# A change to a kernel

A Trainium2 kernel in raw Bass. Each change is traced through the code before it is run; then its result is given, and at the end why.

## The inputs

From the reference program:

~~~python
kernel_name = 'mk_flamingo_gated_d1_seqx_r4_7d5304'
~~~

The reference program's inputs, by name, type and shape:

~~~text
x: float32 [16, 128, 256]
ctx_1024: float32 [16, 128, 256]
g_xattn: float32 [1]
g_ffn: float32 [1]
L0_xattn_Wq: float32 [256, 256]
L0_xattn_Wk: float32 [256, 256]
L0_xattn_Wv: float32 [256, 256]
L0_xattn_Wo: float32 [256, 256]
L0_xattn_bo: float32 [256]
L0_ffn_controller: float32 [256, 32, 4]
L0_ffn_f1: float32 [256, 32, 4, 32]
L0_ffn_bias: float32 [32, 4, 32]
L0_ffn_f2: float32 [32, 4, 32, 256]
~~~

## The kernel

This version passes the check below. Parts that the changes do not touch are left out, as marked.

~~~python
from contextlib import ExitStack
import concourse.bass as bass
from concourse import mybir
F32 = mybir.dt.float32
F32R = mybir.dt.float32r
I32 = mybir.dt.int32
BF16 = mybir.dt.bfloat16
ALU = mybir.AluOpType
ACT = mybir.ActivationFunctionType
AX_X = mybir.AxisListType.X
P = 128
NB = 16
E = 256
KH = E // P
H = 16
D = E // H
HC = 4
NC = H // HC
DP = 32
VP = 3 * D
NE, NS, F = 32, 4, 32
SLOTS = NE * NS
T = 32
NG = P // T
GROUPS = NB * NG
HR = 4
NG2 = NB // 2
CH = NB * NC
LT = 8
LA = 10
SLOTS_N = 4 * NB + 17
PARTS = 3
XL = ((0, 2), (2, 4), (4, 8), (8, 12), (12, 16))
TERMS = 6
SROWS = TERMS * D
TROWS = SROWS + PARTS
COPIES = TERMS * 16
STACKS = 4
CR = 4
VR = 3
PR = 4
PAIRS = NE // 2
HALF = P // 2
BIAS_SETS = 4
SENT = (0, 1, 3, 4, 6, 7, 9, 10)
KEPT = tuple(p for p in range(PAIRS) if p not in SENT)
EXPERTS = tuple(e for p in range(PAIRS) for e in
                ((SENT.index(p) // 2 + 4 * (SENT.index(p) % 2), SENT.index(p) // 2 + 4 * (SENT.index(p) % 2) + 8) if p in SENT
                 else (PAIRS + 2 * KEPT.index(p), PAIRS + 2 * KEPT.index(p) + 1)))
YR = 4
OVER = 4 * KH * E * 2 + (1 + 2 * 3) * KH * P - 4 * P
G2 = GROUPS // 2
YK = NB // 2 * 2 * E
SHUT = -3.0e38
RSTD_STAGES = 13
EPS = 1e-5
RSQRT_SEED = float(0x5F3759DF)
NEG = -(2.0 ** 100)
def build(nc, x, ctxT, wattn, gbo, ctrl, wexp, constf, out):
    with ExitStack() as ctx, ExitStack() as early, ExitStack() as routing:
        def sb(name, shape, dt=F32):
            return ctx.enter_context(nc.sbuf_tensor(name, shape, dt))
        def sb_att(name, shape, dt=F32):
            return early.enter_context(nc.sbuf_tensor(name, shape, dt))
        def sem(name):
            return ctx.enter_context(nc.semaphore(name))
        banks = ctx.enter_context(nc.psum_tensor("banks", [P, 8, 512], F32))
        bank = [banks[:, i, :] for i in range(8)]
# ... lines 69 to 93 left out
        hb = sb("hb", [P, HR, 2 * GROUPS])
        parity = sb("parity", [P, 2])
        shut = sb("shut", [P, 2])
        bm = sb("bm", [P, 2, NE])
# ... lines 98 to 124 left out
        permb = routing.enter_context(nc.sbuf_tensor("permb", [P, 2, 2, 2, HALF], F32R))
        routing.enter_context(nc.sbuf_tensor("over_others", [P, OVER], F32))
        rh = routing.enter_context(nc.sbuf_tensor("rh", [P, 4, E], F32R))
        rl = routing.enter_context(nc.sbuf_tensor("rl", [P, 4, E], F32R))
# ... lines 129 to 134 left out
        def by_group(k, b):
            return routed[:, :, :, k, :, 2 * b:2 * b + 2].rearrange("p h d s x -> p (h d) s x")
        def by_column(to):
            return to.rearrange("p (a g s) -> p a s g", a=2 * KH, g=2)
        def by_copy(t, e, c):
            if EXPERTS[e] < PAIRS:
                return t[:, e % HR, :].rearrange("p (c k x) -> p c k x", c=2, k=2)[:, c]
            return t[:, e % HR, :].rearrange("p (k c x) -> p c k x", c=2, k=2)[:, c]
        def columns(e, c):
            return bank[e % HR][:, 0:2 * GROUPS].rearrange("p (k c x) -> p c k x", c=2, k=2)[:, c]
        y_rows = nc.dram_tensor("y_rows", (HALF, GROUPS, E), F32).ap()
# ... lines 146 to 174 left out
        k_done = sem("k_done")
        kh_ready = sem("kh_ready")
        kr_ready = sem("kr_ready")
        km_ready = sem("km_ready")
        kl_ready = sem("kl_ready")
        k_stacked = [sem(f"k_stacked{i}") for i in range(STACKS)]
        q_done = sem("q_done")
        qh_ready = sem("qh_ready")
        qr_ready = sem("qr_ready")
        qm_ready = sem("qm_ready")
        ql_ready = sem("ql_ready")
        q_stacked = [sem(f"q_stacked{i}") for i in range(STACKS)]
        v_done = sem("v_done")
        v_ready = sem("v_ready")
        s_done = sem("s_done")
        max_ready = sem("max_ready")
        mask_placed = sem("mask_placed")
        np_step = sem("np_step")
        np_ready = sem("np_ready")
        nT_done = sem("nT_done")
        nT_ready = sem("nT_ready")
        rows_loaded = [sem(f"rows_loaded{i}") for i in range(2)]
        t_done = sem("t_done")
        p_ready = sem("p_ready")
        pz_ready = sem("pz_ready")
        av_done = sem("av_done")
        rsum_ready = sem("rsum_ready")
        on_ready = sem("on_ready")
        onh_ready = sem("onh_ready")
        onl_ready = sem("onl_ready")
        y_done = sem("y_done")
        xb_ready = sem("xb_ready")
        x1_ready = sem("x1_ready")
        rn_ready = sem("rn_ready")
        rh_ready = sem("rh_ready")
        rl_ready = sem("rl_ready")
        rT_done = sem("rT_done")
        rT_ready = sem("rT_ready")
        lg_done = sem("lg_done")
        lt_ready = sem("lt_ready")
        gmax_ready = sem("gmax_ready")
        perm_ready = sem("perm_ready")
        pm_done = sem("pm_done")
        pm_ready = sem("pm_ready")
        d_done = sem("d_done")
        d_kept = sem("d_kept")
        d_kept_dve = sem("d_kept_dve")
        parity_step = sem("parity_step")
        bm_ready = sem("bm_ready")
        h_done = sem("h_done")
        h_ready_act = sem("h_ready_act")
        h_ready_dve = sem("h_ready_dve")
        e_done = sem("e_done")
        y_loaded = [sem(f"y_loaded{i}") for i in range(2)]
        y_sent = [sem(f"y_sent{i}") for i in range(YR)]
        y_kept_act = sem("y_kept_act")
        y_kept_dve = sem("y_kept_dve")
        yT_done = sem("yT_done")
        ys_ready = [sem(f"ys_ready{i}") for i in range(2)]
        c_done = sem("c_done")
        yo_ready = sem("yo_ready")
        BS, BT, BO, BA, BB = bank[0:2], bank[2:4], bank[4:6], bank[6], bank[7]
        K, Q, V, WO = 0, 1, 2, 3
        block = ctx.enter_context(nc.Block())
        @block.sync
        def _(sp):
            def load_x(i):
                lo, hi = XL[i]
                sp.dma_start(xs[:, lo:hi, :], x[lo:hi].rearrange("b s e -> s b e")).then_inc(x_loaded[i], 16)
            def load_context(g):
                if g >= 2:
                    sp.wait_ge(c_ready, g - 1)
                sp.dma_start(cT[:, g % 2], ctxT[2 * g:2 * g + 2].rearrange("b p k t -> p b k t"))\
                    .then_inc(ctx_loaded[g % 2], 16)
            def stack(st, at, g, parts, i, ready, stacked):
                sp.wait_ge(ready, g + 1)
                sp.dma_start(st[at:SROWS:TERMS, g % STACKS].rearrange("p h b c -> p (h b c)"), parts[:, g % 2, i, :])\
                    .then_inc(stacked[g % STACKS], 16)
            def stack_free(g):
                if g >= STACKS:
                    sp.wait_ge(t_done, 2 * NC * (g - STACKS + 1))
            def place_max(b):
                sp.wait_ge(nT_ready, b + 1)
                sp.dma_start(qst[SROWS:TROWS, (b // 2) % STACKS, :, b % 2, :], nT[:, b % 2, :])\
                    .then_inc(rows_loaded[b % 2], 16)
            def stack_k_high(g):
                stack_free(g)
                for at in (2, 4, 5):
                    stack(kst, at, g, kp, 2, kh_ready, k_stacked)
            def stack_k_mid(g):
                for at in (1, 3):
                    stack(kst, at, g, kp, 1, km_ready, k_stacked)
            def stack_k_low(g):
                stack(kst, 0, g, kp, 0, kl_ready, k_stacked)
            def stack_q_high(g):
                stack_free(g)
                for at in (0, 3, 5):
                    stack(qst, at, g, qp, 0, qh_ready, q_stacked)
            def stack_q_mid(g):
                for at in (1, 4):
                    stack(qst, at, g, qp, 1, qm_ready, q_stacked)
            def stack_q_low(g):
                stack(qst, 2, g, qp, 2, ql_ready, q_stacked)
# ... lines 278 to 328 left out
            def send_rows(q):
                p = SENT[q]
                first = EXPERTS[2 * p]
                for t in range(2):
                    if t == 0:
                        sp.wait_ge(y_kept_act, p + 1)
                    else:
                        sp.wait_ge(y_kept_dve, p + 1)
                    for c in range(2):
# ... lines 338 to 341 left out
            def load_rows(quarter, late):
                for q in (2 * quarter, 2 * quarter + 1):
                    sp.wait_ge(y_sent[q % YR], 4 * 16 * (q // YR + 1))
                if late:
                    sp.wait_ge(e_done, PAIRS // 2)
                sp.dma_start((y0, yw)[late][HALF + quarter::4, :].rearrange("s (k x) -> s k x", k=2),
                             y_rows[quarter::4].rearrange("s (k l x) j -> s k l (x j)", k=2, l=2)[:, :, late])\
                    .then_inc(y_loaded[late], 16)
# ... lines 350 to 369 left out
        def _(pool):
# ... lines 371 to 379 left out
            def context_low(g):
                pool.wait_ge(c_high, g + 1)
                pool.tensor_tensor(cTl[:, g % CR], cT[:, g % 2], cTh[:, g % CR].bitcast(F32), ALU.subtract)\
                    .then_inc(c_ready, 1)
            def low_part(parts, i, rest, mid, g, mid_ready, ready):
                pool.wait_ge(mid_ready, g + 1)
                pool.tensor_tensor(parts[:, g % 2, i, :], rest[:, :], parts[:, g % 2, mid, :], ALU.subtract).then_inc(ready, 1)
            def weight_low(m):
                pool.wait_ge(w_high, m + 1)
                pool.tensor_tensor(wl[:, m], w[:, m], wh[:, m].bitcast(F32), ALU.subtract).then_inc(w_low[m], 1)
            def weight_low_by_dim(m):
                pool.wait_ge(w_high, 1)
                for j in range(2 * KH):
                    out, high = [t[:, m].rearrange("p k (o d h) -> p (k o) d h", o=KH, d=D)[:, j] for t in (wl, wh)]
                    last = pool.tensor_tensor(out, w[:, m].rearrange("p k (o h d) -> p (k o) d h", o=KH, d=D)[:, j],
                                              high.bitcast(F32), ALU.subtract)
                last.then_inc(w_low[m], 1)
            def bias_x(b):
                pool.wait_ge(xn_ready, b + 1)
                pool.tensor_tensor(xs[:, b, :], xs[:, b, :], bo_sb[:, :], ALU.add).then_inc(xb_ready, 1)
            def drop_above(n):
                pool.wait_ge(p_ready, n + 1)
                p = pT[:, n % PR, :].rearrange("p (j q) -> p j q", j=HC)
                pool.affine_select(p, p, [[0, HC], [1, P]], ALU.is_ge, 0.0, base=0, channel_multiplier=-1)\
                    .then_inc(pz_ready, 1)
            def split_max(b):
                m, r = nmax[:, b % 2, :], nrest[:, b % 2, :]
                pool.wait_ge(max_ready, NC * (b + 1))
                if b >= 1:
                    pool.wait_ge(nT_done, b)
                pool.tensor_copy(npart[:, 0, :], m).then_inc(np_step, 1)
                pool.wait_ge(np_step, 3 * b + 1)
                pool.tensor_tensor(r, m, npart[:, 0, :], ALU.subtract).then_inc(np_step, 1)
                pool.wait_ge(np_step, 3 * b + 2)
                pool.tensor_copy(npart[:, 1, :], r).then_inc(np_step, 1)
                pool.wait_ge(np_step, 3 * b + 3)
                pool.tensor_tensor(npart[:, 2, :], r, npart[:, 1, :], ALU.subtract).then_inc(np_ready, 1)
            def split_out(b):
                pool.wait_ge(onh_ready, b + 1)
                if b >= 2:
                    pool.wait_ge(y_done, b - 1)
                pool.tensor_tensor(onl[:, b % 2], on[:, b % 2], onh[:, b % 2].bitcast(F32), ALU.subtract)\
                    .then_inc(onl_ready, 1)
            def split_rows(b, k4):
                pool.wait_ge(rh_ready, b + 1)
                pool.tensor_tensor(rl[:, k4], xn[:, k4], rh[:, k4].bitcast(F32), ALU.subtract).then_inc(rl_ready, 1)
            def rows_high(b):
                pool.wait_ge(rn_ready, b + 1)
                if b >= 4:
                    pool.wait_ge(d_done, b - 3)
                pool.tensor_copy(rh[:, b % 4], xn[:, b % 4]).then_inc(rh_ready, 1)
            pool.wait_ge(ident_loaded, 16)
# ... lines 432 to 439 left out
            for n in range(SLOTS_N):
                s, g = n % 8, n // 8
                if n == 3 or s % 4 == 0 and 1 <= n // 4 - 1 < NB:
                    split_max(n // 4 - 1 if n > 3 else 0)
                if 0 <= n - LT < CH:
                    drop_above(n - LT)
# ... lines 446 to 457 left out
                if n == CH - 8:
                    pool.wait_ge(consts_loaded, 16)
                    pool.tensor_tensor(parity[:, :], groupmask[:, 0:2], groupmask[:, 2:4], ALU.add).then_inc(parity_step, 1)
                    pool.wait_ge(parity_step, 1)
                    pool.tensor_scalar(shut[:, :], parity[:, :], -1.0, -SHUT, ALU.add, ALU.mult).then_inc(parity_step, 1)
                    pool.wait_ge(small_loaded, 16)
                    for k in range(2):
# ... lines 465 to 478 left out
            def biases(q):
                n = NE // BIAS_SETS
                for e in range(q * n, (q + 1) * n):
                    pool.wait_ge(wx_loaded[e], 16)
                for c in range(2):
                    last = pool.tensor_scalar(bm[:, c, q * n:(q + 1) * n], wx[:, q * n:(q + 1) * n, KH * P + E],
                                              parity[:, c:c + 1], shut[:, c:c + 1], ALU.mult, ALU.add)
                last.then_inc(bm_ready, 1)
            pool.wait_ge(parity_step, 2)
            for q in range(BIAS_SETS):
                biases(q)
        @block.tensor
        def _(pe):
            def transpose_x(g, to):
                pe.wait_ge(xn_ready, 2 * g + 2)
                for b in range(2):
                    for h in range(KH):
                        o = (b * KH + h) * P
                        last = pe.transpose(to[:, o:o + P], xn[:, (2 * g + b) % 4, h * P:(h + 1) * P], ident)
                last.then_inc(xT_done, 1)
            def project(to, m, high, low, o, done=None):
                parts = [(wt[:, m, i, o * P:(o + 1) * P], src[:, :, i, :])
                         for i in range(KH) for wt, src in ((wh, high), (wh, low), (wl, high))]
                for q, (stationary, moving) in enumerate(parts):
                    last = pe.matmul(to[:, o * E:(o + 1) * E], stationary, moving,
                                     start=(q == 0), stop=(q == len(parts) - 1))
                if done is not None:
                    last.then_inc(done, 1)
            def project_k(g, o, to):
                if o == 0:
                    pe.wait_ge(c_ready, g + 1)
                project(to, K, cTh[:, g % CR], cTl[:, g % CR], o, k_done if o == KH - 1 else None)
            def project_q(g, o, to):
                if o == 0:
                    pe.wait_ge(xTh_ready, g + 1)
                    pe.wait_ge(xTl_ready, g + 1)
                project(to, Q, xTh, xTl, o, q_done if o == KH - 1 else None)
            def project_rows(to, high, low, m, done):
                parts = [(src[:, i, :], wt[:, m, i, :])
                         for i in range(KH) for src, wt in ((high, wh), (high, wl), (low, wh))]
                for q, (stationary, moving) in enumerate(parts):
                    last = pe.matmul(to[:, 0:E], stationary, moving, start=(q == 0), stop=(q == len(parts) - 1))
                last.then_inc(done, 1)
            def project_v(b):
                g = b // 2
                if b == 0:
                    pe.wait_ge(w_low[V], 1)
                pe.wait_ge(nT_ready, b + 1)
                project_rows(BB, cTh[:, g % CR, b % 2], cTl[:, g % CR, b % 2], V, v_done)
            def project_out(b):
                if b == 0:
                    pe.wait_ge(w_low[WO], 1)
                pe.wait_ge(v_ready, min(b + 4, NB))
                if b >= 1:
                    pe.wait_ge(x1_ready, b)
                pe.wait_ge(onl_ready, b + 1)
                project_rows(BB, onh[:, b % 2], onl[:, b % 2], WO, y_done)
            def heads(n):
                o, e = (n % NC) // 2, n % 2
                return n // NC, [(4 * e + j) * 2 + o for j in range(HC)]
            def scores(n):
                b, idx = heads(n)
                g = b // 2
                if n % 8 == 0:
                    pe.wait_ge(q_stacked[g % STACKS], COPIES * (g // STACKS + 1))
                    pe.wait_ge(k_stacked[g % STACKS], COPIES * (g // STACKS + 1))
                to = BS[n % 2]
                if n < 2:
                    pe.matmul(to[:, :], identb, causal, start=True, stop=False, skip_group_check=True)
                else:
                    pe.wait_ge(mask_placed, n - 1)
                for j, h in enumerate(idx):
                    last = pe.matmul(to[:, j * P:(j + 1) * P], qst[0:SROWS, g % STACKS, h, b % 2, :],
                                     kst[0:SROWS, g % STACKS, h, b % 2, :], start=False, stop=True,
                                     skip_group_check=True)
                last.then_inc(s_done, 1)
            def scores_less_max(n):
                b, idx = heads(n)
                g = b // 2
                if n % NC == 0:
                    pe.wait_ge(rows_loaded[b % 2], 16 * (b // 2 + 1))
                if n >= 2:
                    pe.wait_ge(p_ready, n - 1)
                to = BT[n % 2]
                for j, h in enumerate(idx):
                    last = pe.matmul(to[:, j * P:(j + 1) * P], kst[0:TROWS, g % STACKS, h, b % 2, :],
                                     qst[0:TROWS, g % STACKS, h, b % 2, :], start=True, stop=True)
                last.then_inc(t_done, 1)
            def spread_max(b):
                pe.wait_ge(np_ready, b + 1)
                if b >= 1:
                    pe.wait_ge(v_ready, b)
                if b >= 4:
                    pe.wait_ge(x1_ready, b - 3)
                pe.matmul(BB[0:PARTS * H, 0:P], npart[:, :, :].rearrange("p t h -> p (t h)"), identb,
                          start=True, stop=True).then_inc(nT_done, 1)
            def weigh_v(n):
                b, (o, e) = n // NC, ((n % NC) // 2, n % 2)
                if n % NC == 0:
                    pe.wait_ge(v_ready, b + 1)
                    if b >= 2:
                        pe.wait_ge(on_ready, b - 1)
                pe.wait_ge(pz_ready, n + 1)
                window = slice(D * (1 - e), D * (1 - e) + DP)
                for at, kind in ((0, "v"), (E, "ones")):
                    for j in range(HC):
                        left = va[:, b % VR, o * 8 + 4 * e + j, window] if kind == "v" else ones[:, window]
                        last = pe.matmul(BO[b % 2][j * DP:(j + 1) * DP, at + o * P:at + (o + 1) * P], left,
                                         pT[:, n % PR, j * P:(j + 1) * P], start=(e == 0 and at == 0), stop=(e == 1),
                                         tile_position=(0, j * DP), skip_group_check=True)
                last.then_inc(av_done, 1)
            BR, BL, BP = bank[0], bank[1], (bank[2], bank[7])
            BD = ((bank[3], bank[6]), (bank[4], bank[5]))
            def transpose_r(b):
                pe.wait_ge(rn_ready, b + 1)
                for h in range(KH):
                    last = pe.transpose(BR[:, h * P:(h + 1) * P], xn[:, b % 4, h * P:(h + 1) * P], ident)
                last.then_inc(rT_done, 1)
            def logits(b):
                pe.wait_ge(rT_ready, b + 1)
                if b >= 1:
                    pe.wait_ge(lt_ready, b)
                for h in range(KH):
                    last = pe.matmul(BL[:, 0:P], ctrl_sb[:, h, :], rT[:, h, :], start=(h == 0), stop=(h == KH - 1))
                last.then_inc(lg_done, 1)
            def spread(b):
                pe.wait_ge(perm_ready, b + 1)
                if b >= 2:
                    pe.wait_ge(pm_ready, b - 1)
                pe.transpose(BP[b % 2][:, 0:P], permT[:, b, :], ident).then_inc(pm_done, 1)
            def gather(b):
                k = b % 2
                pe.wait_ge(pm_ready, b + 1)
                pe.wait_ge(rl_ready, b + 1)
                if b >= 2:
                    pe.wait_ge(d_kept, b - 1)
                for h in range(KH):
                    for q, part in enumerate((rh, rl)):
                        for t in range(2):
                            rows = slice(t * HALF, (t + 1) * HALF)
                            last = pe.matmul(BD[k][t][:, h * E:(h + 1) * E], part[rows, b % 4, h * P:(h + 1) * P],
                                             permb[rows, k].rearrange("p d g s -> p (d g s)"),
                                             start=(q == 0), stop=(q == 1), tile_position=(t * HALF, 0),
                                             skip_group_check=True)
                last.then_inc(d_done, 1)
            pe.wait_ge(ident_loaded, 16)
            transpose_x(0, BB)
            pe.wait_ge(w_low[K], 1)
            for o in range(KH):
                project_k(0, o, BA)
            pe.wait_ge(w_low[Q], 1)
            for o in range(KH):
                project_q(0, o, bank[4])
            for o in range(KH):
                project_k(1, o, bank[5])
            transpose_x(1, bank[3])
            pe.wait_ge(kr_ready, 1)
            for o in range(KH):
                project_k(2, o, BA)
            pe.wait_ge(masks_ready, 3)
            pe.wait_ge(ones_ready, 2)
            pe.wait_ge(shift_stacked, 16)
            for n in range(SLOTS_N):
                s, g = n % 8, n // 8
                if 0 <= n - LT < CH:
                    if n == LT:
                        pe.wait_ge(qr_ready, 2)
                    scores_less_max(n - LT)
                if 0 <= n - LA < CH:
                    weigh_v(n - LA)
                if n < CH:
                    scores(n)
                if s % 4 == 1 and 0 <= n // 4 - 1 < NB:
                    if n == 5:
                        pe.wait_ge(xTl_ready, 1)
                    spread_max(n // 4 - 1)
                if s == 0 and 1 <= g < NG2 - 2:
                    project_k(g + 2, 1, BA)
                if s % 4 == 2 and 0 <= n // 4 - 1 < NB:
                    project_v(n // 4 - 1)
                if s == 2 and g + 2 < NG2:
                    pe.wait_ge(kr_ready, g + 3)
                    transpose_x(g + 2, BA)
                if n < KH:
                    project_q(1, n, bank[2])
                if s in (4, 5) and g + 2 < NG2:
                    project_q(g + 2, s - 4, BA)
                if s % 4 == 3 and 0 <= (n - 19) // 4 < NB:
                    project_out((n - 19) // 4)
                if s == 7 and g + 3 < NG2:
                    pe.wait_ge(qr_ready, g + 3)
                    project_k(g + 3, 0, BA)
                if n == CH + 2:
                    pe.wait_ge(max_ready, CH)
                    pe.wait_ge(ctrl_ready, 1)
                    transpose_r(0)
                if n in (CH + 4, CH + 6):
                    logits((n - CH - 4) // 2)
                    transpose_r((n - CH - 2) // 2)
                if n == CH + 10:
                    pe.wait_ge(p_ready, CH)
                    spread(0)
                if n == CH + 12:
                    logits(2)
                    transpose_r(3)
                    gather(0)
            pe.wait_ge(x1_ready, NB)
            spread(1)
            def route(b):
                if b + 2 < NB:
                    logits(b + 2)
                if b + 3 < NB:
                    transpose_r(b + 3)
                if b + 1 < NB:
                    spread(b + 1)
                gather(b)
            for b in range(1, NB):
                route(b)
            def expert_in(e):
                kind, at = int(EXPERTS[e] < PAIRS), EXPERTS[e] % PAIRS
                pe.wait_ge(wx_loaded[e], 16)
                if e >= HR:
                    if e % 2 == 0:
                        pe.wait_ge(h_ready_act, (e - HR) // 2 + 1)
                    else:
                        pe.wait_ge(h_ready_dve, (e - HR) // 2 + 1)
                for h in range(KH):
# ... lines 706 to 712 left out
            def expert_out(p):
# ... lines 714 to 718 left out
                if p in SENT:
                    for e in (2 * p, 2 * p + 1):
                        for t in range(2):
                            f = slice(t * HALF, (t + 1) * HALF)
                            last = pe.matmul(bank[4 + 2 * (p % 2) + t][:, (e % 2) * E:(e % 2 + 1) * E],
                                             hb[f, e % HR, :],
                                             wx[f, e, KH * P:KH * P + E], start=True, stop=True,
                                             tile_position=(t * HALF, 0), skip_group_check=True)
                else:
                    for e in (2 * p, 2 * p + 1):
                        for h in range(KH):
# ... lines 730 to 745 left out
            BC = bank[0:2]
            def kept(b):
                if b % 4 == 1:
                    pe.wait_ge(ys_ready[1], b // 4 + 1)
                else:
                    pe.wait_ge(ys_ready[0], b - (b + 2) // 4 + 1)
            def transpose_y(b):
                if b >= 6:
                    kept(b - 6)
                for i in range(2):
                    for h in range(KH):
                        last = pe.transpose(bank[2 + b % 6][:, i * E + h * P:i * E + (h + 1) * P],
                                            routed[:, h, 0, :, :, 2 * b + i].rearrange("p k s -> p (k s)"), ident)
                last.then_inc(yT_done, 1)
# ... lines 760 to 782 left out
        def _(act):
# ... lines 784 to 788 left out
            def context_high(g):
                act.wait_ge(ctx_loaded[g % 2], 16 * (g // 2 + 1))
                if g >= CR:
                    act.wait_ge(v_done, 2 * (g - CR + 1))
                act.activation(cTh[:, g % CR], cT[:, g % 2], ACT.Copy).then_inc(c_high, 1)
            def by_dim(t, m):
                return t[:, m].rearrange("p k (o h d) -> p (k o) d h", o=KH, d=D)
            def weight_high(m):
                act.wait_ge(w_loaded[m], 16)
                if m in (K, Q):
                    for j in range(2 * KH):
                        last = act.activation(wh[:, m].rearrange("p k (o d h) -> p (k o) d h", o=KH, d=D)[:, j],
                                              by_dim(w, m)[:, j], ACT.Copy)
                else:
                    last = act.activation(wh[:, m], w[:, m], ACT.Copy)
                last.then_inc(w_high, 1)
            def high_part(parts, i, of, g, done, stacked, ready):
                act.wait_ge(done, g + 1)
                if g >= 2:
                    act.wait_ge(stacked[(g - 2) % STACKS], COPIES * ((g - 2) // STACKS + 1))
                act.activation(parts[:, g % 2, i, :], of, ACT.Copy).then_inc(ready, 1)
            def mid_part(parts, rest, g, rest_ready, ready):
                act.wait_ge(rest_ready, g + 1)
                act.activation(parts[:, g % 2, 1, :], rest[:, :], ACT.Copy).then_inc(ready, 1)
            def k_high(g, of=BA):
                high_part(kp, 2, of, g, k_done, k_stacked, kh_ready)
            def q_high(g, of=BA):
                high_part(qp, 0, of, g, q_done, q_stacked, qh_ready)
            def k_mid(g):
                mid_part(kp, kr, g, kr_ready, km_ready)
            def q_mid(g):
                mid_part(qp, qr, g, qr_ready, qm_ready)
            def xT_high(g, of=BA):
                act.wait_ge(xT_done, g + 1)
                if g >= 1:
                    act.wait_ge(q_done, g)
                act.activation(xTh[:, :, :, :], of.rearrange("p (b k t) -> p b k t", b=2, k=KH), ACT.Copy)\
                    .then_inc(xTh_ready, 1)
            def keep_v(b):
                act.wait_ge(v_done, b + 1)
                if b == 0:
                    act.wait_ge(ones_ready, 2)
                if b >= VR:
                    act.wait_ge(av_done, NC * (b - VR + 1))
                act.activation(va[:, b % VR, :, D:2 * D], BB[:, 0:E].rearrange("p (h d) -> p h d", h=H), ACT.Copy)\
                    .then_inc(v_ready, 1)
            def exps(n):
                act.wait_ge(t_done, n + 1)
                if n >= PR:
                    act.wait_ge(av_done, n - PR + 1)
                act.activation(pT[:, n % PR, :], BT[n % 2], ACT.Exp, scale=float(D) ** -0.5).then_inc(p_ready, 1)
            def place_mask(n):
                act.wait_ge(max_ready, n - 1)
                act.activation(BS[n % 2], causal, ACT.Copy).then_inc(mask_placed, 1)
            def keep_max(b):
                act.wait_ge(nT_done, b + 1)
                if b >= 2:
                    act.wait_ge(rows_loaded[b % 2], 16 * (b // 2))
                act.activation(nT[:, b % 2, :], BB[0:PARTS * H, 0:P], ACT.Copy).then_inc(nT_ready, 1)
            def out_high(b):
                act.wait_ge(on_ready, b + 1)
                if b >= 2:
                    act.wait_ge(y_done, b - 1)
                act.activation(onh[:, b % 2], on[:, b % 2], ACT.Copy).then_inc(onh_ready, 1)
            def rows_high(b):
                act.wait_ge(rn_ready, b + 1)
                act.activation(rh[:, b % 4], xn[:, b % 4], ACT.Copy).then_inc(rh_ready, 1)
            def keep_r(b):
                act.wait_ge(rT_done, b + 1)
                act.activation(rT[:, :, :], bank[0][:, 0:E].rearrange("p (h t) -> p h t", h=KH), ACT.Copy)\
                    .then_inc(rT_ready, 1)
            def place_max(b):
                act.wait_ge(nT_ready, b + 1)
                act.dma_start(qst[SROWS:TROWS, (b // 2) % STACKS, :, b % 2, :], nT[:, b % 2, :])\
                    .then_inc(rows_loaded[b % 2], 16)
            weight_high(K)
            context_high(0)
            weight_high(Q)
            context_high(1)
            xT_high(0, BB)
            weight_high(V)
            k_high(0)
            context_high(2)
            k_mid(0)
            q_high(0, bank[4])
            q_mid(0)
            k_high(1, bank[5])
            act.wait_ge(gates_loaded, 16)
            act.activation(tg[:, :], gates_sb[:, :], ACT.Tanh).then_inc(tanh_ready, 1)
            k_mid(1)
            xT_high(1, bank[3])
            for n in range(SLOTS_N):
                s, g = n % 8, n // 8
                if 1 <= n < CH - 1:
                    place_mask(n + 1)
                if s == 3 and g + 2 < NG2:
                    xT_high(g + 2)
                if s % 4 == 3 and 0 <= n // 4 - 1 < NB:
                    keep_v(n // 4 - 1)
                if s % 4 == 3 and 0 <= n // 4 - 3 < NB:
                    out_high(n // 4 - 3)
                if 0 <= n - LT < CH:
                    exps(n - LT)
                if s % 4 == 1 and 0 <= n // 4 - 1 < NB:
                    keep_max(n // 4 - 1)
                    if n // 4 - 1 < 2:
                        place_max(n // 4 - 1)
                if s == 1 and g + 2 < NG2:
                    k_high(g + 2)
                if n == 2:
                    q_high(1, bank[2])
                if s == 2 and g + 2 < NG2:
                    k_mid(g + 2)
                if n == 3:
                    q_mid(1)
                if n == 15:
                    weight_high(WO)
                if s == 4 and g + 3 < NG2:
                    context_high(g + 3)
                if s == 6 and g + 2 < NG2:
                    q_high(g + 2)
                if s == 7 and g + 2 < NG2:
                    q_mid(g + 2)
                if CH - 1 <= n < CH + 2:
                    rows_high(n - CH + 1)
                if n in (CH + 2, CH + 4, CH + 6):
                    keep_r((n - CH - 2) // 2)
            def keep_d(b, halves=2):
                act.wait_ge(d_done, b + 1)
                for t in range(halves):
                    last = act.activation(by_group(t, b), by_column(bank[((3, 6), (4, 5))[b % 2][t]]), ACT.Copy)
                last.then_inc(d_kept, 1)
            for b in range(NB):
                if b + 3 < NB:
                    keep_r(b + 3)
                keep_d(b, 2 if b < NB - 2 else 1)
            def hidden(e):
                act.wait_ge(h_done, e + 1)
                if e >= HR:
                    act.wait_ge(e_done, (e - HR) // 2 + 1)
                if e % (NE // BIAS_SETS) == 0:
                    act.wait_ge(bm_ready, e // (NE // BIAS_SETS) + 1)
                for c in range(2):
                    last = act.activation(by_copy(hb, e, c), columns(e, c), ACT.Relu, bias=bm[:, c, e:e + 1])
                last.then_inc(h_ready_act, 1)
            def keep_y(p):
                act.wait_ge(e_done, p + 1)
                if p in SENT:
                    q = SENT.index(p)
                    if q >= YR:
                        act.wait_ge(y_sent[q % YR], 4 * 16 * (q // YR))
                    act.activation(sent[q % YR][0], bank[4 + 2 * (p % 2)], ACT.Copy).then_inc(y_kept_act, 1)
                else:
                    at = KEPT.index(p) * 2 * G2
                    act.activation(by_set[:, 0, :, :, at:at + 2 * G2],
                                   bank[4 + 2 * (p % 2)].rearrange("p (h c x) -> p h c x", h=KH, c=4), ACT.Copy)\
                        .then_inc(y_kept_act, 1)
            hidden(0)
            for p in range(PAIRS):
                if p < PAIRS - 1:
                    hidden(2 * p + 2)
                keep_y(p)
            for b in range(NB):
                if b % 4 != 1:
                    act.wait_ge(yT_done, b + 1)
                    for k in range(2):
                        at = k * YK + b % (NB // 2) * 2 * E
                        last = act.activation((y0, yw)[b // (NB // 2)][0:HALF, at:at + 2 * E],
                                              bank[2 + b % 6][k * HALF:(k + 1) * HALF], ACT.Copy)
                    last.then_inc(ys_ready[0], 1)
        @block.vector
        def _(dve):
            steps = [0]
            chain = {}
            def step(ins, lo):
                steps[0] += 1
                chain[lo] = steps[0]
                ins.then_inc(dve_step, 1)
            def rstd(stage, lo, hi):
                m, q, v, y, t = mv[:, lo:hi, 0], mv[:, lo:hi, 1], ve[:, lo:hi], rs[:, lo:hi], nt[:, lo:hi]
                if stage > 0 or lo in chain:
                    dve.wait_ge(dve_step, chain[lo])
                if stage == 0:
                    dve.tensor_tensor(m, stats[:, lo:hi, 1], stats[:, lo:hi, 4], ALU.add)
                    dve.tensor_tensor(q, stats[:, lo:hi, 1], stats[:, lo:hi, 4], ALU.subtract)
                    step(dve.tensor_tensor(v, stats[:, lo:hi, 2], stats[:, lo:hi, 5], ALU.add), lo)
                elif stage == 1:
                    dve.tensor_scalar(m, m, 0.5, None, ALU.mult)
                    dve.tensor_scalar(v, v, 1.0 / E, EPS, ALU.mult, ALU.add)
                    step(dve.tensor_tensor(q, q, q, ALU.mult), lo)
                elif stage == 2:
                    step(dve.scalar_tensor_tensor(v, q, 0.25, v, ALU.mult, ALU.add), lo)
                elif stage == 3:
                    dve.tensor_scalar(y.bitcast(I32), v.bitcast(I32), -0.5, RSQRT_SEED, ALU.mult, ALU.add)
                    step(dve.tensor_scalar(q, v, -0.5, None, ALU.mult), lo)
                elif stage % 3 == 1:
                    step(dve.tensor_tensor(t, q, y, ALU.mult), lo)
                elif stage % 3 == 2:
                    step(dve.tensor_tensor(t, t, y, ALU.mult), lo)
                else:
                    step(dve.scalar_tensor_tensor(y, t, 1.5, y, ALU.add, ALU.mult), lo)
            def rstd_ready(lo):
                dve.wait_ge(dve_step, chain[lo])
            def statistics(lo, hi, of):
                for b in range(lo, hi):
                    for i, (first, end) in enumerate(XL):
                        if b == first or b == lo and first < b < end:
                            dve.wait_ge(x_loaded[i], 16)
                    last = dve.bn_stats(stats[:, b, :], xs[:, b, :])
                step(last, of)
            dve.memset(warm[:, :], 0.0).then_inc(act_warm, 1)
            dve.memset(shift[:, :], 1.0).then_inc(shift_ready, 1)
            def normalize(b, ready):
                dve.tensor_scalar(xn[:, b % 4, :], xs[:, b, :], mv[:, b, 0:1], rs[:, b:b + 1],
                                  ALU.subtract, ALU.mult).then_inc(ready, 1)
            def normalize_x(b):
                if b >= 4:
                    dve.wait_ge(xT_done, (b - 4) // 2 + 1)
                normalize(b, xn_ready)
            def weight_low(m):
                dve.wait_ge(w_high, m + 1)
                for j in range(2 * KH):
                    by_dim = [t[:, m].rearrange("p k (o d h) -> p (k o) d h", o=KH, d=D)[:, j] for t in (wl, wh)]
                    last = dve.tensor_tensor(by_dim[0], w[:, m].rearrange("p k (o h d) -> p (k o) d h", o=KH, d=D)[:, j],
                                             by_dim[1].bitcast(F32), ALU.subtract)
                last.then_inc(w_low[m], 1)
            def k_rest(g, of=BA):
                dve.wait_ge(kh_ready, g + 1)
                if g >= 1:
                    dve.wait_ge(kl_ready, g)
                dve.tensor_tensor(kr[:, :], of, kp[:, g % 2, 2, :], ALU.subtract).then_inc(kr_ready, 1)
            def q_rest(g, of=BA):
                dve.wait_ge(qh_ready, g + 1)
                if g >= 1:
                    dve.wait_ge(ql_ready, g)
                dve.tensor_tensor(qr[:, :], of, qp[:, g % 2, 0, :], ALU.subtract).then_inc(qr_ready, 1)
            def q_low_first():
                dve.wait_ge(qm_ready, 1)
                dve.tensor_tensor(qp[:, 0, 2, :], qr[:, :], qp[:, 0, 1, :], ALU.subtract).then_inc(ql_ready, 1)
            def xT_low(g, of=BA):
                dve.wait_ge(xTh_ready, g + 1)
                dve.tensor_tensor(xTl[:, :, :, :], of.rearrange("p (b k t) -> p b k t", b=2, k=KH),
                                  xTh[:, :, :, :].bitcast(F32), ALU.subtract).then_inc(xTl_ready, 1)
            def row_max(n):
                b, o, e = n // NC, (n % NC) // 2, n % 2
                dve.wait_ge(s_done, n + 1)
                dve.tensor_reduce(nmax[:, b % 2, :].rearrange("p (e j o) -> p e o j", e=2, o=KH)[:, e, o],
                                  BS[n % 2].rearrange("p (j t) -> p j t", j=HC), AX_X, ALU.max, negate=True)\
                    .then_inc(max_ready, 1)
            def weigh_out(b):
                dve.wait_ge(av_done, NC * (b + 1))
                dve.reciprocal(rsum[:, :, :], BO[b % 2][:, E:2 * E].rearrange("p (h t) -> p h t", h=KH))\
                    .then_inc(rsum_ready, 1)
                dve.wait_ge(rsum_ready, b + 1)
                if b >= 2:
                    dve.wait_ge(onl_ready, b - 1)
                dve.tensor_tensor(on[:, b % 2], BO[b % 2][:, 0:E].rearrange("p (h t) -> p h t", h=KH), rsum[:, :, :],
                                  ALU.mult).then_inc(on_ready, 1)
            def residual(b):
                dve.wait_ge(y_done, b + 1)
                dve.wait_ge(xb_ready, b + 1)
                dve.scalar_tensor_tensor(xs[:, b, :], BB[:, 0:E], tg[:, 0:1], xs[:, b, :], ALU.mult, ALU.add)\
                    .then_inc(x1_ready, 1)
                dve.wait_ge(x1_ready, b + 1)
                dve.bn_stats(stats[:, b, :], xs[:, b, :]).then_inc(stats_ready, 1)
            def tied(b):
                return bank[6][:, b * P:(b + 1) * P] if b < 2 else bank[(2, 7)[b % 2]][:, P:2 * P]
            def add_ramp(b):
                dve.wait_ge(lg_done, b + 1)
                dve.tensor_tensor(tied(b), bank[1][:, 0:P], tie, ALU.add).then_inc(lt_ready, 1)
            def pick(b):
                lg = tied(b).rearrange("p (g t) -> p g t", g=NG)
                if b > 0:
                    dve.wait_ge(perm_ready, b)
                dve.wait_ge(lt_ready, b + 1)
                dve.tensor_reduce(gmax[:, :], lg, AX_X, ALU.max).then_inc(gmax_ready, 1)
                dve.wait_ge(gmax_ready, b + 1)
                dve.tensor_tensor(permT[:, b, :].rearrange("p (g t) -> p g t", g=NG), lg,
                                  gmax[:, :, None].to_broadcast([P, NG, T]), ALU.is_equal).then_inc(perm_ready, 1)
            def spread(b):
                dve.wait_ge(pm_done, b + 1)
                if b >= 2:
                    dve.wait_ge(d_done, b - 1)
                if b == 0:
                    dve.wait_ge(parity_step, 1)
                dve.tensor_tensor(permb[:, b % 2],
                                  bank[(2, 7)[b % 2]][:, 0:P].rearrange("p (d s) -> p d s", d=2)[:, :, None, :]
                                  .to_broadcast([P, 2, 2, HALF]),
                                  parity[:, None, :, None].to_broadcast([P, 2, 2, HALF]), ALU.mult).then_inc(pm_ready, 1)
            def stages(lo, hi, first, end):
                for stage in range(first, min(end, RSTD_STAGES)):
                    rstd(stage, lo, hi)
            statistics(0, 2, 0)
            stages(0, 2, 0, RSTD_STAGES)
            rstd_ready(0)
            normalize_x(0)
            normalize_x(1)
            weight_low(Q)
            statistics(2, 4, 2)
            xT_low(0, BB)
            statistics(4, 8, 2)
            k_rest(0)
            stages(2, 8, 0, 8)
            q_rest(0, bank[4])
            stages(2, 8, 8, 10)
            q_low_first()
            stages(2, 8, 10, RSTD_STAGES)
            rstd_ready(2)
            normalize_x(2)
            normalize_x(3)
            k_rest(1, bank[5])
            xT_low(1, bank[3])
            dve.wait_ge(gates_loaded, 16)
            dve.wait_ge(tanh_ready, 1)
            dve.tensor_scalar(bo_sb[:, :], bo_sb[:, :], tg[:, 0:1], None, ALU.mult).then_inc(bo_ready, 1)
            late = 8
            for n in range(SLOTS_N):
                s, g = n % 8, n // 8
                if s % 4 == 0 and 0 <= (n - 20) // 4 < NB:
                    residual((n - 20) // 4)
                if n < CH:
                    row_max(n)
                if s in (0, 1) and g + 2 < NG2:
                    normalize_x(2 * (g + 2) + s)
                if s == 1 and g + 2 < NG2:
                    k_rest(g + 2)
                if n == 2:
                    q_rest(1, bank[2])
                if s == 3 and g + 2 < NG2:
                    xT_low(g + 2)
                if s == 6 and g + 2 < NG2:
                    q_rest(g + 2)
                if s % 4 == 2 and 0 <= n // 4 - 3 < NB:
                    weigh_out(n // 4 - 3)
                for lo, first in ((8, 7), (12, 16)):
                    if first <= n < first + 2:
                        statistics(lo + 2 * (n - first), lo + 2 * (n - first) + 2, lo)
                    if first + 2 <= n < first + 9:
                        stages(lo, lo + 4, 2 * (n - first - 2), 2 * (n - first - 2) + 2)
                    if n == first + 8:
                        rstd_ready(lo)
                if n == CH - 15:
                    dve.wait_ge(stats_ready, late)
                if 0 <= n - CH + 15 < RSTD_STAGES:
                    stages(0, late, n - CH + 15, n - CH + 16)
                if n == CH + 1:
                    dve.wait_ge(stats_ready, 12)
                if 0 <= n - CH - 1 < RSTD_STAGES:
                    stages(late, 12, n - CH - 1, n - CH)
                if CH - 2 <= n < CH + 2:
                    if n == CH - 2:
                        rstd_ready(0)
                    normalize(n - CH + 2, rn_ready)
                if n in (CH + 5, CH + 7):
                    if n == CH + 5:
                        dve.wait_ge(consts_loaded, 16)
                    add_ramp((n - CH - 5) // 2)
                    pick((n - CH - 5) // 2)
                if n == CH + 11:
                    spread(0)
                if n == CH + 12:
                    add_ramp(2)
                    dve.wait_ge(rl_ready, 1)
                    normalize(4, rn_ready)
                    pick(2)
            spread(1)
            dve.wait_ge(stats_ready, NB)
            def route(b):
                if b + 4 in (late, 12):
                    rstd_ready(b + 4)
                stages(12, NB, 2 * (b - 1), 2 * b - 1)
                if b + 2 < NB:
                    add_ramp(b + 2)
                if b + 4 < NB:
                    dve.wait_ge(rl_ready, b + 1)
                    normalize(b + 4, rn_ready)
                stages(12, NB, 2 * b - 1, 2 * b)
                if b + 2 < NB:
                    pick(b + 2)
                if b + 1 < NB:
                    spread(b + 1)
            for b in range(1, NB):
                route(b)
            for b in range(NB - 2, NB):
                dve.wait_ge(d_done, b + 1)
                dve.tensor_copy(by_group(1, b), by_column(bank[(6, 5)[b % 2]]))\
                    .then_inc(d_kept_dve, 1)
            def hidden(e):
                dve.wait_ge(h_done, e + 1)
                if e >= HR:
                    dve.wait_ge(e_done, (e - HR) // 2 + 1)
                if e % (NE // BIAS_SETS) == 1:
                    dve.wait_ge(bm_ready, e // (NE // BIAS_SETS) + 1)
                for c in range(2):
                    last = dve.tensor_scalar(by_copy(hb, e, c), columns(e, c), bm[:, c, e:e + 1], 0.0, ALU.add, ALU.max)
                last.then_inc(h_ready_dve, 1)
            def keep_y(p):
                dve.wait_ge(e_done, p + 1)
                if p in SENT:
                    q = SENT.index(p)
                    if q >= YR:
                        dve.wait_ge(y_sent[q % YR], 4 * 16 * (q // YR))
                    dve.tensor_copy(sent[q % YR][1], bank[5 + 2 * (p % 2)]).then_inc(y_kept_dve, 1)
                else:
                    at = KEPT.index(p) * 2 * G2
                    dve.tensor_copy(by_set[:, 1, :, :, at:at + 2 * G2],
                                    bank[5 + 2 * (p % 2)].rearrange("p (h c x) -> p h c x", h=KH, c=4))\
                        .then_inc(y_kept_dve, 1)
            hidden(1)
            for p in range(PAIRS):
# ... lines 1199 to 1201 left out
            def keep_ys(b):
                dve.wait_ge(yT_done, b + 1)
                for k in range(2):
                    at = k * YK + b % (NB // 2) * 2 * E
                    last = dve.tensor_copy((y0, yw)[b // (NB // 2)][0:HALF, at:at + 2 * E],
                                           bank[2 + b % 6][k * HALF:(k + 1) * HALF])
                last.then_inc(ys_ready[1], 1)
# ... lines 1209 to 1215 left out
def constants():
    import numpy as np
    rows = np.arange(P)
    ident = np.eye(P, dtype=np.float32)
    heads = ((rows[:, None] // D) % HC == np.arange(HC)[None, :]).astype(np.float32)
    step = np.arange(T, dtype=np.float32) * (np.float32(1e-6) / np.float32(T - 1))
    ramp = np.broadcast_to(np.tile(step, NG)[None, :], (P, P))
    groups = (rows[:, None] // T == np.arange(NG)[None, :]).astype(np.float32)
    mask = np.where(np.arange(DP)[None, :] <= rows[:, None] % DP, 0.0, NEG).astype(np.float32)
    return np.concatenate([ident, heads, ramp, groups, mask], axis=1)
def kernel(**inputs):
# ... lines 1227 to 1231 left out
    def halves(m):
        return m.reshape(KH, P, -1).transpose(1, 0, 2)
# ... lines 1234 to 1247 left out
    for name, v in laid.items():
        v = _np.ascontiguousarray(v)
        arrays[f"in_{name}_dram"] = v
        args.append(nc.dram_tensor(f"in_{name}_dram", v.shape, _mybir.dt.from_np(v.dtype), kind="ExternalInput").ap())
    args.append(nc.dram_tensor("out_0_dram", (NB, P, E), F32, kind="ExternalOutput").ap())
# ... lines 1253 to 1256 left out
~~~

## The check

Each version is built for the chip and then run in the instruction-level simulator with its race detector on. The run must end, and the outputs must be finite and agree with the reference within bounds. A version can fail by a data race, a semaphore race, a deadlock, NaN or inf, wrong values, a read of memory that it has not written, or a refusal by the build. The simulator fills memory that was never written with NaN and refuses most reads of bytes that still belong to an earlier tile. The race detector takes semaphore waits and drains, with what follows from them, as order. Queue order serves between TensorE's matmuls and transposes, except in the row-tile case below; on another engine it does not order a compute instruction's write after an earlier compute instruction's read, whatever the distance. It also counts as data races, when nothing orders them, two engines on one PSUM bank and 32-partition quadrant, reads included; two matmuls from different row tiles of one tiling mode into one bank and quadrant; and two Pool instructions in which different Q7 cores both read or both write the same 16 partitions, the cores being counted from each operand's start partition. A wait on an engine's compute instruction covers its earlier compute instructions. Most reads of SBUF or PSUM bytes last written under another tensor's name are refused, padding included.

## Change 1, to the kernel above

~~~diff
--- before.py
+++ after.py
@@ -216,6 +216,7 @@
         perm_ready = sem("perm_ready")
         pm_done = sem("pm_done")
         pm_ready = sem("pm_ready")
+        pm_ready_act = sem("pm_ready_act")
         d_done = sem("d_done")
         d_kept = sem("d_kept")
         d_kept_dve = sem("d_kept_dve")
@@ -603,12 +604,17 @@
                 last.then_inc(lg_done, 1)
             def spread(b):
                 pe.wait_ge(perm_ready, b + 1)
-                if b >= 2:
-                    pe.wait_ge(pm_ready, b - 1)
+                if b >= 4:
+                    pe.wait_ge(pm_ready, b - 3)
+                elif b >= 2:
+                    pe.wait_ge(pm_ready_act, b - 1)
                 pe.transpose(BP[b % 2][:, 0:P], permT[:, b, :], ident).then_inc(pm_done, 1)
             def gather(b):
                 k = b % 2
-                pe.wait_ge(pm_ready, b + 1)
+                if b < 2:
+                    pe.wait_ge(pm_ready_act, b + 1)
+                else:
+                    pe.wait_ge(pm_ready, b - 1)
                 pe.wait_ge(rl_ready, b + 1)
                 if b >= 2:
                     pe.wait_ge(d_kept, b - 1)
@@ -644,10 +650,10 @@
                     if n == LT:
                         pe.wait_ge(qr_ready, 2)
                     scores_less_max(n - LT)
+                if n < CH:
+                    scores(n)
                 if 0 <= n - LA < CH:
                     weigh_v(n - LA)
-                if n < CH:
-                    scores(n)
                 if s % 4 == 1 and 0 <= n // 4 - 1 < NB:
                     if n == 5:
                         pe.wait_ge(xTl_ready, 1)
@@ -861,6 +867,14 @@
                 act.wait_ge(nT_ready, b + 1)
                 act.dma_start(qst[SROWS:TROWS, (b // 2) % STACKS, :, b % 2, :], nT[:, b % 2, :])\
                     .then_inc(rows_loaded[b % 2], 16)
+            def spread(b):
+                act.wait_ge(pm_done, b + 1)
+                if b == 0:
+                    act.wait_ge(parity_step, 1)
+                for g in range(2):
+                    last = act.activation(permb[:, b, :, g, :], bank[(2, 7)[b]][:, 0:P].rearrange("p (d s) -> p d s", d=2),
+                                          ACT.Copy, scale=parity[:, g:g + 1])
+                last.then_inc(pm_ready_act, 1)
             weight_high(K)
             context_high(0)
             weight_high(Q)
@@ -913,6 +927,8 @@
                     rows_high(n - CH + 1)
                 if n in (CH + 2, CH + 4, CH + 6):
                     keep_r((n - CH - 2) // 2)
+                if n == CH + 10:
+                    spread(0)
             def keep_d(b, halves=2):
                 act.wait_ge(d_done, b + 1)
                 for t in range(halves):
@@ -922,6 +938,8 @@
                 if b + 3 < NB:
                     keep_r(b + 3)
                 keep_d(b, 2 if b < NB - 2 else 1)
+                if b == 0:
+                    spread(1)
             def hidden(e):
                 act.wait_ge(h_done, e + 1)
                 if e >= HR:
@@ -1054,6 +1072,8 @@
             def tied(b):
                 return bank[6][:, b * P:(b + 1) * P] if b < 2 else bank[(2, 7)[b % 2]][:, P:2 * P]
             def add_ramp(b):
+                if b in (2, 3):
+                    dve.wait_ge(pm_ready_act, b - 1)
                 dve.wait_ge(lg_done, b + 1)
                 dve.tensor_tensor(tied(b), bank[1][:, 0:P], tie, ALU.add).then_inc(lt_ready, 1)
             def pick(b):
@@ -1067,10 +1087,7 @@
                                   gmax[:, :, None].to_broadcast([P, NG, T]), ALU.is_equal).then_inc(perm_ready, 1)
             def spread(b):
                 dve.wait_ge(pm_done, b + 1)
-                if b >= 2:
-                    dve.wait_ge(d_done, b - 1)
-                if b == 0:
-                    dve.wait_ge(parity_step, 1)
+                dve.wait_ge(d_done, b - 1)
                 dve.tensor_tensor(permb[:, b % 2],
                                   bank[(2, 7)[b % 2]][:, 0:P].rearrange("p (d s) -> p d s", d=2)[:, :, None, :]
                                   .to_broadcast([P, 2, 2, HALF]),
@@ -1144,14 +1161,11 @@
                         dve.wait_ge(consts_loaded, 16)
                     add_ramp((n - CH - 5) // 2)
                     pick((n - CH - 5) // 2)
-                if n == CH + 11:
-                    spread(0)
                 if n == CH + 12:
                     add_ramp(2)
                     dve.wait_ge(rl_ready, 1)
                     normalize(4, rn_ready)
                     pick(2)
-            spread(1)
             dve.wait_ge(stats_ready, NB)
             def route(b):
                 if b + 4 in (late, 12):
~~~

### Trace

1. The diff, hunk by hunk.
- Hunk 1: new semaphore `pm_ready_act`.
- Hunk 2: PE `spread` and `gather` split their waits between `pm_ready` and `pm_ready_act`; banks 2 and 7, `permb`.
- Hunk 3: PE issues `scores(n)` before `weigh_v(n - LA)`; banks 0, 1, 4, 5.
- Hunk 4: new ACT `spread(b)`: reads `bank[(2, 7)[b]][:, 0:P]`, writes `permb[:, b, :, g, :]` (F32R), scale `parity`, increments `pm_ready_act`.
- Hunk 5: ACT `spread(0)` at n = CH+10 = 74.
- Hunk 6: ACT `spread(1)` after `keep_d(0)`.
- Hunk 7: DVE `add_ramp(2)`, `add_ramp(3)` wait on `pm_ready_act`.
- Hunk 8: DVE `spread` waits `d_done >= b - 1` always; the `parity_step` wait goes.
- Hunk 9: DVE `spread(0)`, `spread(1)` removed.

2. Counts. DVE `spread(b)` now runs b = 2..15 and raises `pm_ready` to b-1. `gather(2)` needs 1, `gather(15)` needs 14: each is its own block. PE `spread(b)` overwrites the bank read by spread b-2, whose count is b-3: b=4 needs 1, b=15 needs 12. For b = 2, 3 it needs `pm_ready_act` 1, 2, which ACT spreads 0, 1 give. `pm_ready_act` has one incrementer and ends at 2. The counts match.

3. Reorder on PE. Can `scores(n)` block `weigh_v(n-10)` in a cycle? `scores(n)` needs `mask_placed >= n-1`, from ACT `place_mask(n)`, first in ACT slot n-1, which needs `row_max(n-2)`. Everything ACT issues before it lies in slots up to n-2. There `exps(n-10)` needs `av_done >= n-13`, from PE slot n-4, already issued. At n%8 == 0 `scores` also needs `q_stacked`, `k_stacked` for g = n//8: for g >= 2 ACT `q_mid(g)` at slot n-9, DVE `q_rest` at n-10 (for g = 1 slots 3 and 2, for g = 0 before the loop), and `stack_free` needing `t_done >= 8(g-3)`, long since issued. The SP and Pool loop lines are left out. In the printed lines nothing `scores(n)` needs depends on `weigh_v(n-10)`.

Does any wait rely on `s_done` covering `weigh_v` of the same slot? `row_max(n)` touches BS and `nmax` only. `exps`, `keep_v` and `weigh_out` wait on `av_done` directly. Conversely `av_done` now covers more. Both use row tile 0 and different banks, so queue order between them suffices.

4. ACT `spread(0)` at slot 74. It waits `pm_done >= 1`. PE `spread(0)` at slot 74 needs `p_ready >= 64` (last `exps` at ACT slot 71) and `perm_ready >= 1` (DVE slot 69). No cycle. ACT reads bank 2; who else touches bank 2? `scores_less_max` is earlier on PE and covered by `pm_done`. DVE `add_ramp(2)` writes `bank[2][:, P:2P]` at slot 76 and now waits `pm_ready_act >= 1`; `pick(2)` follows it through `lt_ready`. PE `spread(2)` waits `perm_ready >= 3` and `pm_ready_act >= 1`. Bank 2 is closed.

`parity` is written by Pool at n = 56 with `parity_step` 1, and ACT waits for it. The only other printed increment is Pool's second one, behind `pool.wait_ge(parity_step, 1)`.

5. DVE lost its `parity_step` wait. DVE `spread(2)` reads `parity`; DVE has earlier waited `pm_ready_act >= 1` in `add_ramp(2)`, which follows ACT's wait on `parity_step`. The check counts what follows from waits, so the read is ordered.

6. First write of `permb` by ACT. `permb` lives in the `routing` stack and may alias attention tensors; the allocation lines are left out. The old DVE write at slot 75 came after `pm_done >= 1`, `weigh_out(15)` at slot 74 (`av_done >= 64`, `onl_ready >= 14`) and `residual(13)` at slot 72 (`y_done >= 14`). The ACT write follows `pm_done >= 1`, which covers every PE instruction through `weigh_v(63)` at slot 73 and `project_out(13)` at slot 71, whose wait was `onl_ready >= 14`. What ACT lacks is DVE's own progress after `weigh_out(14)` at slot 70 (ACT's `out_high(14)` waited for it) up to slot 74, on `xs`, `stats`, `on`, `rsum` among others. `xs`, `on` and `rsum` stay live past slot 74 in the old code, and `stats` is read afterwards, so they are unlikely aliases; the padding `over_others` follows `permb`. This cannot be shown fully from the printed lines.

7. ACT `spread(1)`, the deadlock question. ACT order: `keep_r(3)`, `keep_d(0)`, `spread(1)`, `keep_r(4)`, `keep_d(1)`. PE slot 76: `logits(2)`, `transpose_r(3)`, `gather(0)`; `gather(0)` needs `pm_ready_act >= 1`, given at 74. PE then finishes slot 79 `project_out(15)`, waits `x1_ready >= 16`, issues `spread(1)`. `residual(15)` is at DVE slot 80 and needs `y_done >= 16`; `project_out(15)` needs `onl_ready >= 16`, through `out_high(15)` at ACT slot 75, after `spread(0)` and before the blocking `spread(1)`. DVE slot 76 `add_ramp(2)` needs only `pm_ready_act >= 1` and `lg_done >= 3`. So `pm_done` reaches 2.

PE `route(1)`: `logits(3)` needs `rT_ready >= 4` (`keep_r(3)`) and `lt_ready >= 3`; `transpose_r(4)` needs `normalize(4)` at slot 76; `spread(2)`; `gather(1)` needs `pm_ready_act >= 2`, which needs only `pm_done >= 2` and `d_done >= 1`. DVE `route(1)`: `add_ramp(3)` needs `pm_ready_act >= 2`, `lg_done >= 4`, both available; `normalize(5)` needs `rl_ready >= 2`; `spread(2)` needs `pm_done >= 3`, `d_done >= 1`. `keep_r(4)` needs `rT_done >= 5`, issued before `gather(1)`. No cycle appears.

8. Bank 7 around ACT `spread(1)`. Earlier readers: DVE `residual(15)`, ordered by PE's `x1_ready >= 16` before the transpose. Later: `add_ramp(3)` writes `bank[7][:, P:2P]` behind `pm_ready_act >= 2`; PE `spread(3)` waits the same. `permb[:, 1]` is read by `gather(1)`, and DVE `spread(3)` rewrites it after `d_done >= 2`; `spread(2)` rewrites slot 0 after `d_done >= 1`, and `gather(0)` followed ACT's write.

Banks 3 and 6: `gather(0)` writes them. `tied(0)`, `tied(1)` sit in bank 6, read by `pick(0)`, `pick(1)` at DVE slots 69 and 71. Previously `gather(0)` waited `pm_ready >= 1`, from DVE `spread(0)` at slot 75, which covered `pick(1)`. That wait is now on ACT. What does PE know of DVE at `gather(0)`? `perm_ready >= 1` covers `pick(0)`. `logits(2)` waits `lt_ready >= 2`: `add_ramp(1)`, before `pick(1)`. `rn_ready >= 4` is slot 65. `project_out(14)` at PE slot 75 waits `x1_ready >= 14`: `residual(13)` at DVE slot 72, issued after `pick(1)` at slot 71. A wait on an engine's compute instruction covers its earlier compute instructions, so `pick(1)` is ordered before `gather(0)` at slot 76. Bank 3's last `exps` is covered by `p_ready >= 64`.

9. Operands. ACT reads PSUM, writes SBUF as [P, 2, 64] with matching input; `scale` is a [P, 1] fp32 pointer, which the Trainium skill, ScalarE: Activation LUTs, lists as allowed for an ACTIVATE. It does not say whether Copy restricts it. F32R output from ACT Copy occurs already in `rows_high`. The two activations write disjoint g slices, and together all of `permb[:, b]`; values are 0/1 times 0/1, equal to the DVE product.

10. Weighing. No fault is found. The riskiest access is `gather(0)` writing bank 6 after `pick(1)`, closed by `pe.wait_ge(x1_ready, b)` in `project_out(14)`. Remaining doubt lies in the unseen aliasing of `permb` and the Copy with pointer scale. The version should pass.

Verdict before the run: it passes the check (chance of passing: 82 in 100).

### Result

The version passed the check. It also gave the right result on a Trainium2 chip.

## Why change 1 passed

A near version failed with a data race:

~~~text
PsumBankConflict: PSUM bank conflict (core 0): DVE WRITE(banks) and the earlier Activation READ(banks) both use PSUM bank 2, partitions 0-31, and nothing orders them: the earlier instruction is Activation instruction #246 and engine DVE is only synchronized with Activation instructions through #244.
Prior Instruction I-4318 : ACT Activation out=[dt.float32r@permb_set+64:[[512, 128], [128, 2], [1, 64]]] in=[dt.float32@banks_set+1024:[[4096, 128], [1, 128]], 0, dt.float32@parity_set+1:[[2, 128], [1, 1]], 0] func=ActivationFunctionType.Copy  update:S[pm_ready_act]++1
[cut]
~~~

From that version to this one:

~~~diff
--- before.py
+++ after.py
@@ -1073,4 +1073,6 @@
                 return bank[6][:, b * P:(b + 1) * P] if b < 2 else bank[(2, 7)[b % 2]][:, P:2 * P]
             def add_ramp(b):
+                if b in (2, 3):
+                    dve.wait_ge(pm_ready_act, b - 1)
                 dve.wait_ge(lg_done, b + 1)
                 dve.tensor_tensor(tied(b), bank[1][:, 0:P], tie, ALU.add).then_inc(lt_ready, 1)
~~~

The change moves the reads of banks 2 and 7 in `spread(0)` and `spread(1)` from DVE to ACT, while for b >= 2 DVE still writes `tied(b)` = `bank[(2, 7)[b % 2]][:, P:2 * P]`. In the kernel before the change, both accesses stood on DVE, so this pair could not be a conflict between two engines. ACT `spread` reads columns `0:P` and `add_ramp` writes `P:2 * P`. The Trainium skill, PSUM — Partial Sum Buffer, says two engines on one bank and quadrant collide even at disjoint columns, and the check counts this as a race.

The line `dve.wait_ge(pm_ready_act, b - 1)` for b in (2, 3) closes it: 1 covers `spread(0)` on bank 2, 2 covers `spread(1)` on bank 7. The increment sits on the last activation and covers the earlier one.

The near version lacks this wait. Its message names a DVE write against ACT read I-4318 on bank 2, partitions 0-31. I-4318 writes `permb`, reads `parity_set+1` and increments `pm_ready_act`: the g = 1 activation of `spread(0)`. DVE was synchronized only through #244, and I-4318 is #246. The DVE write is likely `add_ramp(2)`; its line is cut. Bank 7 with `add_ramp(3)` would likely conflict the same way (not run).

The trace in hindsight. The forecast was right. Step 4 decided it, quoting the `pm_ready_act >= 1` wait in `add_ramp(2)`; step 8 did the same for bank 7.

Step 8 names a sound closer for bank 6: "`project_out(14)` ... waits `x1_ready >= 14`" before `gather(0)`. Issue slot 75 gives (75 - 19) // 4 = 14, and `residual(13)` is at slot 72, so this recounts correctly and stands. One remark in step 6 is false: `rsum` does not stay live past slot 74 in the printed code, since its last use there is `weigh_out(15)` in that slot; `xs` and `on` do.

Steps 3 and 6 rested on left-out lines: the SP and Pool loops and the allocations around `permb`. The simulator pass shows no aliasing race there. The build and the chip run settle step 9's doubt about Copy with a pointer scale. Step 10 ranked bank 6 riskiest; the near version failed on bank 2.

To carry over. When a PSUM read moves from one engine to another, list every other engine's access to that bank, at other columns too, and find a semaphore wait for each pair that used to share an engine.
